# A change to a kernel

A Trainium2 kernel in raw Bass. Each change is traced through the code before it is run; then its result is given, and at the end why.

## The inputs

From the reference program:

~~~python
kernel_name = 'mk_decoder_postln_d2_seqx_r4_9d2732'
~~~

The reference program's inputs, by name, type and shape:

~~~text
x: float32 [4, 512, 256]
ctx_512: float32 [4, 1601, 128]
L0_attn_in_proj_weight: float32 [768, 256]
L0_attn_in_proj_bias: float32 [768]
L0_attn_out_proj_weight: float32 [256, 256]
L0_attn_out_proj_bias: float32 [256]
L0_xattn_Wq: float32 [256, 256]
L0_xattn_bq: float32 [256]
L0_xattn_Wk: float32 [128, 256]
L0_xattn_bk: float32 [256]
L0_xattn_Wv: float32 [128, 256]
L0_xattn_bv: float32 [256]
L0_ffn_w_router: float32 [16, 256]
L0_ffn_gate_up_proj: float32 [16, 256, 1024]
L0_ffn_down_proj: float32 [16, 512, 256]
L0_ffn_w_gate: float32 [512, 256]
L0_ffn_w_up: float32 [512, 256]
L0_ffn_w_down: float32 [256, 512]
L1_attn_wq_w: float32 [256, 256]
L1_attn_wq_b: float32 [256]
L1_attn_wk_w: float32 [256, 256]
L1_attn_wk_b: float32 [256]
L1_attn_wv_w: float32 [256, 256]
L1_attn_wv_b: float32 [256]
L1_attn_wo_w: float32 [256, 256]
L1_attn_wo_b: float32 [256]
L1_xattn_Wq: float32 [256, 256]
L1_xattn_bq: float32 [256]
L1_xattn_Wk: float32 [128, 256]
L1_xattn_bk: float32 [256]
L1_xattn_Wv: float32 [128, 256]
L1_xattn_bv: float32 [256]
L1_xattn_Wo: float32 [256, 256]
L1_xattn_bo: float32 [256]
L1_ffn_Wq: float32 [256, 256]
L1_ffn_routers: float32 [255, 256]
L1_ffn_leaf_keys: float32 [256, 256]
L1_ffn_leaf_values: float32 [256, 256]
L1_ffn_Wout_w: float32 [256, 256]
L1_ffn_Wout_b: float32 [256]
~~~

## The kernel

This version passes the check below. Parts that the changes do not touch are left out, as marked.

~~~python
from contextlib import ExitStack
import numpy as np
import concourse.bass as bass
from concourse import mybir
F32 = mybir.dt.float32
BF16 = mybir.dt.bfloat16
I32 = mybir.dt.int32
ALU = mybir.AluOpType
ACT = mybir.ActivationFunctionType
AX = mybir.AxisListType.X
P = 128
B, L, D = 4, 512, 256
N = B * L
T = N // P
TB = L // P
# ... lines 16 to 19 left out
E, F = 16, 512
# ... lines 21 to 24 left out
G = 4
# ... lines 26 to 38 left out
ETILES = (N - E) // P + E
# ... lines 40 to 46 left out
class Tail:
    def __init__(self, env, c, name, banks, tiles, kc, behind=0, inputs=True, copied=False, slots=None, scaled=False):
        self.env, self.tiles, self.kc, self.banks, self.behind = env, tiles, kc, banks, behind
# ... lines 50 to 53 left out
        sb, sem = env.alloc(c)
# ... lines 55 to 74 left out
        self.s_xT = sem(name + "_xT")
# ... lines 76 to 79 left out
    def free(self, engine, sem, c, ring=None):
# ... lines 81 to 88 left out
    def turn(self, pe, ps, i, src):
        for k in range(KD):
            at = (k * self.tc + i) * P
            last = pe.transpose(ps[:, at:at + P], src[:, k * P:(k + 1) * P], self.env.ident)
        return last
    def pe_in(self, pe, c, nat, ready):
        self.free(pe, self.s_cT, c, self.slots[0])
        if self.shared and c > self.behind:
            pe.wait_ge(self.s_xT, c - self.behind)
# ... lines 98 to 173 left out
    def pe_out(self, pe, c):
        pe.wait_ge(self.s_xn, c + 1)
        self.free(pe, self.s_xT, c, self.slots[2])
# ... lines 177 to 179 left out
    def act_out(self, act, c):
# ... lines 181 to 187 left out
        last.then_inc(self.s_xT, 1)
# ... lines 189 to 198 left out
class Split:
    def __init__(self, env, c, name, width, bias, dst, slots, ring, rope=None, width_of=None, homes=None):
        self.env, self.width, self.bias, self.dst, self.rope, self.ring = env, width, bias, dst, rope, ring
# ... lines 202 to 205 left out
        sb, sem = env.alloc(c)
# ... lines 207 to 267 left out
    def sp_out(self, sp, n):
        sp.wait_ge(self.s_lo, n + 1)
        for dst, parts in zip(self.dst(n), self.slots(n)):
            for s0, slots, j, same in slot_runs(parts):
                src = self.parts[:, n % self.ring, j:j + (1 if same else slots), 0:self.width_of(n)]
                if same:
                    src = src.to_broadcast([P, slots, self.width_of(n)])
                to = dst if len(parts) == 1 else dst[:, s0:s0 + slots, :]
                sp.dma_start(to, src).then_inc(self.s_out[n % self.ring], 16)
# ... lines 277 to 283 left out
        self.env = env
        sb, sem = env.alloc(c)
# ... lines 286 to 313 left out
        self.env = env
        sb, sem = env.alloc(c)
# ... lines 316 to 350 left out
                           ALU.subtract).then_inc(self.s_lo, 1)
    def sp_out(self, sp, n):
        k0, k1 = WholeKeys.cut(n)
        sp.wait_ge(self.s_lo, n + 1)
        sp.dma_start(self.env.kx[n // 2 * P:(n // 2 + 1) * P, :, k0:k1],
                     self.parts[:, n % 2, :, 0:k1 - k0]).then_inc(self.s_out[n % 2], 16)
    def sp_end(self, sp):
        for u in range(2):
            sp.wait_ge(self.s_out[u], 16 * WholeKeys.PIECES // 2)
class Values:
    def __init__(self, env, c, name, items, dst):
        self.env, self.items, self.dst = env, items, dst
        sb, sem = env.alloc(c)
        self.v = sb(name + "_v", [P, 2, 4, H * VW], F32)
        self.s_zero = sem(name + "_zero")
        self.s_ones = sem(name + "_ones")
        self.s_full = sem(name + "_vfull")
        self.s_v = sem(name + "_v")
        self.s_out = [sem(f"{name}_vout{u}") for u in range(2)]
        self.sent = [0, 0]
        self.sent_before = []
        for n, (b, kts, rows) in enumerate(items):
            self.sent_before.append(self.sent[n % 2])
            self.sent[n % 2] += 16 * len(kts)
    def init(self, engine):
        v = self.v[:, :, :, :].rearrange("p u k (h w) -> p (u k h) w", w=VW)
        engine.memset(v[:, :, HD + 1:VW], 0.0).then_inc(self.s_zero, 1)
        engine.wait_ge(self.s_zero, 1)
        engine.memset(v[:, :, HD:HD + 1], 1.0).then_inc(self.s_ones, 1)
    def act_copy(self, act, n, ps):
        b, kts, rows = self.items[n]
        k = len(kts)
        if n == 0:
            act.wait_ge(self.s_ones, 1)
        act.wait_ge(self.s_full, n + 1)
        if n >= 2:
            act.wait_ge(self.s_out[n % 2], self.sent_before[n])
        out = self.v[0:rows, n % 2, 0:k, :].rearrange("p k (h w) -> p (k h) w", w=VW)[:, :, 0:HD]
        act.activation(out, ps[0:rows, 0:k * D].rearrange("p (h d) -> p h d", d=HD), ACT.Copy).then_inc(self.s_v, 1)
    def sp_out(self, sp, n):
        b, kts, rows = self.items[n]
        sp.wait_ge(self.s_v, n + 1)
        for i, kt in enumerate(kts):
            sp.dma_start(self.dst[b * G:(b + 1) * G, kt * P:kt * P + rows, :].rearrange("g p n -> p g n"),
                         self.v[0:rows, n % 2, i, :].rearrange("p (g n) -> p g n", g=G)).then_inc(self.s_out[n % 2], 16)
    def sp_end(self, sp):
        for u in range(2):
            sp.wait_ge(self.s_out[u], self.sent[u])
def l0_attn(nc, env):
    w, PS = env.w, env.PS
    W3 = 3 * D
    tiles = lambda c: [s * TB + c for s in range(B)]
    PAIRS = 4 * TB
    vitems = [(b, kts, ctx_rows(kts[-1])) for b in range(B) for kts in ((0, 1, 2, 3), (4, 5, 6, 7), (8, 9, 10, 11), (12,))]
    assert PAIRS == len(vitems) == WholeKeys.PIECES
    V_PS = PS[:, 4 * BANK:6 * BANK]
    K_PS = PS[:, 6 * BANK:8 * BANK]
    Q_BANK = lambda c, s: 4 if c == 0 and s % 2 else 0
    PAIRS_AFTER = (((0,), (), (1,), ()), ((2,), (3,), (), (4,)), ((5,), (6,), (7,), (8,)), ((9,), (10, 11), (12, 13), (14, 15)))
    with ExitStack() as c_:
        sb, sem = env.alloc(c_)
        tail = Tail(env, c_, "t0", (2, 0, 2), tiles, KD, copied=True)
        keys = WholeKeys(env, c_)
        val = Values(env, c_, "xv", vitems, env.vx)
        qkv = sb("qkv", [P, 2, B, W3], F32)
        prod = sb("prod", [P, 2, B, D], F32)
        half = sb("half", [P, 2, D], F32)
        sc = sb("sc", [P, B, B, H], F32)
        mx = sb("mx", [P, B, H], F32)
        ex = sb("ex", [P, B, B, H], F32)
        sm = sb("sm", [P, B, H], F32)
        rs = sb("rs", [P, B, H], F32)
        cx = sb("cx", [P, 2, B, D], F32)
        zt = sb("zt", [P, D], F32)
        ones3 = sb("ones3", [3, P], BF16)
        bparts = sb("bparts", [3, W3], BF16)
        brow = sb("brow", [3, 2, W3], F32)
        bpart = sb("bpart", [3, 2, W3], BF16)
        s_const = sem("ld_const")
        s_xT = [sem(f"ld_xT{c}") for c in range(TB)]
# ... lines 431 to 436 stand in the diff
        s_zd = sem("zero_dram", keep=True)
        s_bp = sem("a0_bparts")
        s_ps = sem("a0_ps")
        s_qkv = sem("a0_qkv")
        s_sh = sem("a0_shift")
        s_ex = sem("a0_exp")
        s_dve = sem("a0_dve")
        s_cx = sem("a0_cx")
        s_used = sem("a0_used")
        s_bkb = sem("c0_bkb")
        s_wps = sem("c0_wps")
        s_cps = sem("c0_cps")
        bkb = sb("bkb", [P, KD, P], F32)
        W_PS, C_PS = PS[:, 6 * BANK:7 * BANK], PS[:, 7 * BANK:8 * BANK]
        LOADS_C = 16 * (len(env.loads["c"]) + 1)
        ZR = 8
# ... lines 453 to 460 stand in the diff
                                     ).then_inc(s_xT[c], 16)
                for b in range(B):
                    sp.dma_start(env.ctxT[:, b * CTX:(b + 1) * CTX], env.d["ctxT"][:, b * CTX:(b + 1) * CTX]).then_inc(s_c[b], 16)
                    if b == 0:
                        sp.dma_start(env.x[:, :, :], env.d["x"].rearrange("(t p) n -> p t n", p=P)).then_inc(s_x, 16)
                sp.dma_start(env.cf[:, CF_FIRST:CF], env.d["cf"][:, CF_FIRST:CF]).then_inc(s_wc, 16)
                for p in range(PAIRS):
                    keys.sp_out(sp, p)
                    val.sp_out(sp, p)
                keys.sp_end(sp)
                val.sp_end(sp)
                sp.wait_ge(s_wc, 16 * (len(env.loads["c"]) + 1))
                sp.wait_ge(s_zd, 16 * -(-ETILES // ZR))
            @block.tensor
            def _(pe):
                def project(c, s):
                    n = c * B + s
                    if c >= 1:
                        pe.wait_ge(s_qkv, n)
                    elif n >= 2:
                        pe.wait_ge(s_qkv, n - 1)
                    if s == 0:
                        pe.wait_ge(s_xT[c], 16 * KD)
                    if s == 2 and c >= 2:
                        pe.wait_ge(tail.s_pr, c - 1)
                    t = s * TB + c
                    bank = lambda e: (Q_BANK(c, s) + e) * BANK
                    for e in range(2):
                        o = PS[:, bank(e):bank(e) + W3 // 2]
                        cols = slice(e * W3 // 2, (e + 1) * W3 // 2)
                        for k in range(KD):
                            pe.matmul(o, env.xT[:, k, t * P:(t + 1) * P], w["a0_in"][:, k, cols],
                                      start=(k == 0), stop=False)
                    if n == 0:
                        pe.wait_ge(s_bp, 1)
                    for e in range(2):
                        last = pe.matmul(PS[:, bank(e):bank(e) + W3 // 2], ones3[:, :],
                                         bparts[:, e * W3 // 2:(e + 1) * W3 // 2], start=False, stop=True)
                    last.then_inc(s_ps, 1)
                def pair(p):
                    b, m = divmod(p // 2, KD)
                    if p % (2 * KD) == 0:
                        pe.wait_ge(s_c[b], 16)
                    if p >= 1:
                        pe.wait_ge(keys.s_k, p)
                    k0, k1 = WholeKeys.cut(p)
                    for q in range(k0, k1, BANK):
                        e = min(q + BANK, k1)
                        last = pe.matmul(K_PS[:, q - k0:e - k0], w["x_wk"][:, m * P:(m + 1) * P],
                                         env.ctxT[:, b * CTX + q:b * CTX + e], start=True, stop=True)
                    last.then_inc(keys.s_full, 1)
                    vb, kts, rows = vitems[p]
                    pe.wait_ge(s_c[vb], 16)
                    if p >= 1:
                        pe.wait_ge(val.s_v, p)
                    for j, kt in enumerate(kts):
                        last = pe.matmul(V_PS[0:rows, j * D:(j + 1) * D],
# ... lines 518 to 527 stand in the diff
                def output(c, read):
                    pe.wait_ge(s_qkv, read)
                    tail.pe_proj(pe, c, lambda k: w["a0_out"][:, k, :])
                def matrices():
                    pe.wait_ge(s_wc, LOADS_C)
                    pe.wait_ge(keys.s_k, PAIRS)
                    for m in range(KD):
                        for k in range(KD):
                            pe.matmul(W_PS[:, m * CD:(m + 1) * CD], w["c0_wqT"][:, k, m * P:(m + 1) * P], w["c0_wkT"][:, k, :],
                                      start=(k == 0), stop=(k == KD - 1))
                    for k in range(KD):
                        last = pe.matmul(W_PS[:, KD * CD:KD * CD + 1], w["c0_wkT"][:, k, :], w["c0_bq"][:, k:k + 1],
                                         start=(k == 0), stop=(k == KD - 1))
                    last.then_inc(s_wps, 1)
                    pe.wait_ge(s_bkb, 1)
                    for k in range(KD):
                        pe.matmul(C_PS[:, 0:D], bkb[:, k, :], w["c0_wqT"][:, k, :], start=(k == 0), stop=(k == KD - 1))
                    for k in range(KD):
                        last = pe.matmul(C_PS[:, D:D + 1], bkb[:, k, :], w["c0_bq"][:, k:k + 1],
                                         start=(k == 0), stop=(k == KD - 1))
                    last.then_inc(s_cps, 1)
                for c in range(TB):
                    ahead = c + 1 < TB
                    if ahead:
                        project(c + 1, 0)
                    for p in PAIRS_AFTER[c][0]:
                        pair(p)
                    if c >= 1:
                        into(c - 1)
                    if ahead:
                        project(c + 1, 1)
                    if c >= 1:
                        output(c - 1, B * (c + 1) + 2 if ahead else B * TB)
                    for p in PAIRS_AFTER[c][1]:
                        pair(p)
                    if ahead:
                        project(c + 1, 2)
                    for p in PAIRS_AFTER[c][2]:
                        pair(p)
                    if c >= 1:
                        tail.pe_out(pe, c - 1)
                    if ahead:
                        project(c + 1, 3)
                    for p in PAIRS_AFTER[c][3]:
                        pair(p)
                into(TB - 1)
                output(TB - 1, B * TB)
                matrices()
                tail.pe_out(pe, TB - 1)
# ... lines 577 to 583 stand in the diff
                act.activation(env.cb[:, :], env.cf[:, 0:P], ACT.Copy)
                def read(c, s):
                    act.wait_ge(s_ps, c * B + s + 1)
                    if c >= 2 and s == 0:
                        act.wait_ge(s_used, c - 1)
                    act.activation(qkv[:, c % 2, s, :].rearrange("p (e n) -> p e n", e=2),
                                   PS[:, Q_BANK(c, s) * BANK:(Q_BANK(c, s) + 2) * BANK].rearrange("p (e n) -> p e n", e=2)[:, :, 0:W3 // 2],
                                   ACT.Copy).then_inc(s_qkv, 1)
                def pair(p):
                    if p == 0:
                        act.wait_ge(s_wa, 16 * (len(env.loads["a"]) - 2))
                    keys.act_copy(act, p, K_PS[:, 0:WholeKeys.width(p)], w["x_bk"][:, p // 2 % KD:p // 2 % KD + 1])
                    val.act_copy(act, p, V_PS)
                for s in range(B):
                    read(0, s)
                for c in range(TB):
                    ahead = c + 1 < TB
                    if ahead:
                        read(c + 1, 0)
                    for p in PAIRS_AFTER[c][0]:
                        pair(p)
                    if c >= 1:
                        tail.act_in(act, c - 1)
                    if ahead:
                        read(c + 1, 1)
                    if c >= 1:
                        tail.act_proj(act, c - 1)
                    act.wait_ge(s_sh, c + 1)
                    act.activation(ex[:, :, :, :].rearrange("p a b h -> p (a b h)"),
                                   sc[:, :, :, :].rearrange("p a b h -> p (a b h)"), ACT.Exp,
                                   scale=SCALE).then_inc(s_ex, 1)
                    for p in PAIRS_AFTER[c][1]:
                        pair(p)
                    if ahead:
                        read(c + 1, 2)
                    for p in PAIRS_AFTER[c][2]:
                        pair(p)
                    if c >= 1:
                        tail.act_out(act, c - 1)
                    if ahead:
                        read(c + 1, 3)
                    for p in PAIRS_AFTER[c][3]:
                        pair(p)
                tail.act_in(act, TB - 1)
                tail.act_proj(act, TB - 1)
                act.wait_ge(s_wps, 1)
                act.activation(env.wf[:, :], W_PS[:, 0:KD * CD + 1], ACT.Copy)
                tail.act_out(act, TB - 1)
            @block.gpsimd
            def _(pool):
                pool.memset(zt[:, :], 0.0).then_inc(s_zt, 1)
                pool.memset(env.mhalf, -0.5)
                val.init(pool)
                pool.wait_ge(s_zt, 1)
                pool.wait_ge(s_x, 16)
                for i in range(0, ETILES, ZR):
                    n = min(ZR, ETILES - i)
                    pool.dma_start(env.xg[i * P:(i + n) * P, :].rearrange("(a p) n -> p a n", p=P),
                                   zt[:, :].unsqueeze(1).to_broadcast([P, n, D])).then_inc(s_zd, 16)
                pool.wait_ge(s_wa, 16 * (len(env.loads["a"]) - 2))
                for c in range(TB):
                    tail.pool_residual(pool, c, lambda t: w["a0_bout"])
                    if c >= 1:
                        tail.pool_rstd(pool, c - 1)
                tail.pool_rstd(pool, TB - 1)
            @block.vector
            def _(dve):
                steps = [0]
                def link(ins):
                    steps[0] += 1
                    ins.then_inc(s_dve, 1)
                    dve.wait_ge(s_dve, steps[0])
                def attend(c):
                    v5 = qkv[:, c % 2, :, :].rearrange("p s (h n) -> p s h n", n=3 * HD)
                    dve.wait_ge(s_qkv, B * (c + 1))
                    for s in range(B):
                        pr = prod[:, s % 2, :, :].rearrange("p t (h d) -> p t h d", d=HD)
                        link(dve.tensor_tensor(pr, v5[:, s, :, 0:HD].unsqueeze(1).to_broadcast([P, B, H, HD]),
                                               v5[:, :, :, HD:2 * HD], ALU.mult))
                        last = dve.tensor_reduce(sc[:, s, :, :].rearrange("p t h -> p (t h)"),
                                                 prod[:, s % 2, :, :].rearrange("p t (h d) -> p (t h) d", d=HD), AX, ALU.add)
                    link(last)
                    link(dve.tensor_reduce(mx[:, :, :], sc[:, :, :, :].rearrange("p s t h -> p s h t"), AX, ALU.max))
                    dve.tensor_tensor(sc[:, :, :, :], sc[:, :, :, :],
                                      mx[:, :, :].unsqueeze(2).to_broadcast([P, B, B, H]),
                                      ALU.subtract).then_inc(s_sh, 1)
                    if c >= 1:
                        tail.dve_add(dve, c - 1)
                        tail.dve_norm(dve, c - 1)
                    dve.wait_ge(s_ex, c + 1)
                    link(dve.tensor_reduce(sm[:, :, :], ex[:, :, :, :].rearrange("p s t h -> p s h t"), AX, ALU.add))
                    link(dve.reciprocal(rs[:, :, :], sm[:, :, :]))
                    link(dve.tensor_tensor(ex[:, :, :, :], ex[:, :, :, :],
                                           rs[:, :, :].unsqueeze(2).to_broadcast([P, B, B, H]), ALU.mult))
                    if c >= 2:
                        dve.wait_ge(tail.s_cT_ps, c - 1)
                    for s in range(B):
                        pr = prod[:, s % 2, :, :].rearrange("p t (h d) -> p t h d", d=HD)
                        m = dve.tensor_tensor(pr, ex[:, s, :, :].unsqueeze(3).to_broadcast([P, B, H, HD]),
                                              v5[:, :, :, 2 * HD:3 * HD], ALU.mult)
                        if s == B - 1:
                            m.then_inc(s_used, 1)
                            dve.wait_ge(s_used, c + 1)
                        else:
                            link(m)
                        link(dve.tensor_tensor(half[:, :, :], prod[:, s % 2, 0:2, :], prod[:, s % 2, 2:4, :], ALU.add))
# ... lines 690 to 702 stand in the diff
                                         ALU.mult, ALU.add).then_inc(s_bp, 1)
                for c in range(TB):
                    attend(c)
                dve.wait_ge(s_wc, LOADS_C)
                dve.tensor_copy(bkb[:, :, :], w["c0_bk"].unsqueeze(2).to_broadcast([P, KD, P])).then_inc(s_bkb, 1)
                tail.dve_add(dve, TB - 1)
                tail.dve_norm(dve, TB - 1)
                dve.wait_ge(s_cps, 1)
                dve.tensor_copy(env.crow[:, :], C_PS[:, 0:D + 1])
def l0_xattn(nc, env):
    w, PS = env.w, env.PS
    S_PS = PS[:, 0:4 * BANK]
    P_PS = PS[:, 4 * BANK:6 * BANK]
    M_PS = PS[:, 6 * BANK:7 * BANK]
    O_PS = PS[:, 7 * BANK:8 * BANK]
    env.logits = M_PS[:, P:P + T * E]
    with ExitStack() as c_:
        sb, sem = env.alloc(c_)
        ctx_sb = sb("ctx_sb", [P, B, CT, CD], F32)
        kp = KeyParts(env, c_)
        PIECES = WholeKeys.PIECES
        pieces_at = lambda t: (t - 1,) if 1 <= t <= PIECES else ()
        assert PIECES <= T
        wf, crow = env.wf, env.crow
        byc = sb("byc", [P, T, D], F32)
        cx = sb("cx0", [P, T], F32)
        qk = sb("qk", [P, N], F32)
        pr = sb("pr", [P, 2, CTX], F32)
        pT = sb("pT", [P, 2, CT, P], F32)
        zT = sb("zT", [P, 2, P], F32)
        mxs = sb("mxs", [P, T], F32)
        cq = sb("cq", [P, T], F32)
        top = sb("top", [P, T], F32)
        nb = sb("nb", [P, T], F32)
        rsum = sb("rsum", [P, T], F32)
        rinv = sb("rinv", [P, T], F32)
        r = sb("r0", [P, 2, D], F32)
        st = sb("st0", [P, 6], F32)
        mv = sb("mv0", [P, 2], F32)
        ve = sb("ve0", [P, 1], F32)
        rstd = sb("rstd0", [P, 1], F32)
        s_c = [sem(f"c0_ctx{b}") for b in range(B)]
        s_fps = sem("c0_fps")
        s_f = sem("c0_f")
        s_cq = sem("c0_cq")
        s_sps = sem("c0_sps")
        s_mx = sem("c0_mx")
        s_nb = sem("c0_nb")
        s_pr = sem("c0_pr")
        s_pps = sem("c0_pps")
        s_pTa = sem("c0_pTa")
        s_pTd = sem("c0_pTd")
        s_zps = sem("c0_zps")
        s_z = sem("c0_z")
        s_ops = sem("c0_ops")
        s_xb = sem("c0_xb")
        s_dve = sem("c0_dve")
        s_r = sem("c0_r")
        s_ve = sem("c0_ve")
        s_rstd = sem("c0_rstd")
        s_xn = sem("c0_xn")
        s_xps = sem("c0_xps")
        s_xT = sem("c0_xT")
        env.s_fw = sem("f_w")
        ROUNDS = ((0, 8), (8, CT))
        SPLIT = BANK // P
        bank = lambda n: PS[:, n * BANK:(n + 1) * BANK]
        with nc.Block() as block:
            @block.sync
            def _(sp):
                full = (CT - 1) * P
                for n in range(2):
                    kp.sp_load(sp, n)
                for b in range(B):
                    sp.dma_start(ctx_sb[:, b, 0:CT - 1, :],
                                 env.d["ctx"][b, 0:full, :].rearrange("(k p) n -> p k n", p=P)).then_inc(s_c[b], 16)
                    sp.dma_start(ctx_sb[0:ctx_rows(CT - 1), b, CT - 1, :], env.d["ctx"][b, full:CTX, :]).then_inc(s_c[b], 16)
                for dst, src in env.loads["f"]:
                    sp.dma_start(dst, src).then_inc(env.s_fw, 16)
                for n in range(PIECES):
# ... lines 783 to 787 left out
            def _(pe):
# ... lines 789 to 836 left out
                def logits(t):
                    pe.wait_ge(s_xT, t + 1)
# ... lines 839 to 841 left out
                def project(t):
                    pe.wait_ge(s_z, t + 1)
                    if t >= 1:
                        pe.wait_ge(s_xT, t)
# ... lines 846 to 871 left out
            def _(act):
# ... lines 873 to 889 left out
                for t in range(T + 3):
                    if 1 <= t <= T:
                        turned(t - 1, 0)
                    if t >= 3:
                        act.wait_ge(s_xps, t - 2)
                        act.activation(env.xT[:, :, (t - 3) * P:(t - 2) * P],
                                       O_PS[:, D:2 * D].rearrange("p (k n) -> p k n", k=KD), ACT.Copy).then_inc(s_xT, 1)
# ... lines 897 to 972 left out
def l0_ffn(nc, env, hb):
    w, PS = env.w, env.PS
    R = 3
    with ExitStack() as c_:
        sb, sem = env.alloc(c_)
# ... lines 978 to 1003 left out
        def shared_pe(pe, n, halves=range(2)):
            c, f = items[n]
            if n == 0:
                pe.wait_ge(env.s_fw, 16 * len(env.loads["f"]))
# ... lines 1008 to 1031 left out
        with ExitStack() as c2:
# ... lines 1033 to 1071 left out
            with nc.Block() as block:
                @block.sync
                def _(sp):
# ... lines 1075 to 1089 left out
                    for dst, src in env.loads["1"]:
                        sp.dma_start(dst, src).then_inc(s_l1, 16)
# ... lines 1092 to 1105 left out
                    sp.wait_ge(s_l1, 16 * len(env.loads["1"]))
# ... lines 1107 to 1272 left out
def combine_and_prepare(nc, env, hT, xs, slot, hb):
# ... lines 1274 to 1281 left out
    with ExitStack() as c_:
        _, sem = env.alloc(c_)
# ... lines 1284 to 1290 left out
        def dst(n):
# ... lines 1292 to 1295 left out
        sp_ = Split(env, c_, "sqk", L, bias, dst, lambda n: [SLOTS[blocks[n][1]]], 4, homes=lambda n: HOMES[blocks[n][1]],
# ... lines 1297 to 1309 left out
        with nc.Block() as block:
# ... lines 1311 to 1330 left out
            def _(pe):
                pe.sem_inc(tail.s_proj, DONE)
                for c in range(STEPS):
# ... lines 1334 to 1338 left out
                    for n in blocks_at(c):
                        b, name, m = blocks[n]
                        if m == 0:
                            pe.wait_ge(tail.s_xT, TB // 2 * (b + 1))
# ... lines 1343 to 1355 left out
                    for n in units_at(c):
                        if n == 0:
                            pe.wait_ge(tail.s_r, CHUNKS)
                            pe.wait_ge(tail.s_xT, CHUNKS)
# ... lines 1360 to 1421 left out
    def __init__(self, env, c, name, NK, causal, qp, kp, vp, Q=None):
# ... lines 1423 to 1430 left out
        sb, sem = env.alloc(c)
# ... lines 1432 to 1465 left out
class LaterQueries:
    def __init__(self, env, tail, split):
        self.env, self.tail, self.split = env, tail, split
    def ps(self, n):
        return self.env.PS[:, n % 4 * BANK:(n % 4 + 1) * BANK]
    def project(self, pe, n, out, ks=range(KD)):
        env, (b, m) = self.env, divmod(n, KD)
        pe.wait_ge(self.tail.s_xT, TB // 2 * (b + 1))
# ... lines 1474 to 1495 left out
class FirstMaxima:
# ... lines 1497 to 1499 left out
        self.env, self.hb = env, hb
# ... lines 1501 to 1510 left out
        tile, to, width = base(h), place(h, 0), (qt + 1) * P
# ... lines 1512 to 1514 left out
    def dve_unit(self, dve, n):
        h, qt = CAUSAL_UNITS[n]
        dve.wait_ge(self.s_1, n + 1)
        src, col, width = self.bank(n), h % 2 * G * TB // 2 + h // 2 * TB, (qt + 1) * P
        dve.tensor_tensor_reduce(src[:, 0:width], src[:, 0:width], self.env.later[:, L - width:L], 1.0, -3e38,
                                 ALU.add, ALU.max, self.hb.mx[:, 0, col + qt:col + qt + 1]).then_inc(self.s_1free, 1)
def heads_loop(nc, env, name, hb, OT, keys=None, queries=None):
# ... lines 1522 to 1527 left out
    by = lambda g: mx[:, g % 2, :].rearrange("p (o c) -> p o c", o=2)
# ... lines 1529 to 1560 left out
    with ExitStack() as c:
        sb, sem = env.alloc(c)
# ... lines 1563 to 1592 left out
        with nc.Block() as block:
# ... lines 1594 to 1828 left out
            def _(dve):
                def unit(g, n):
                    h, qt, e = units[n]
                    dve.wait_ge(s_1, at(g, n) + 1)
                    src = bank(at(g, n))
                    col = h % 2 * COLS // 2 + h // 2 * TB
                    if qt is None:
                        dve.tensor_reduce(part[:, g % 2, col:col + TB, e], src[:, 0:TB * LEFT].rearrange("p (t k) -> p t k", t=TB),
                                          AX, ALU.max).then_inc(s_1free, 1)
                    elif causal:
                        k1 = (qt + 1) * P
                        dve.tensor_tensor_reduce(src[:, 0:k1], src[:, 0:k1], env.later[:, L - k1:L], 1.0, -3e38,
                                                 ALU.add, ALU.max, mx[:, g % 2, col + qt:col + qt + 1]).then_inc(s_1free, 1)
                    else:
                        dve.tensor_reduce(part[:, g % 2, col + qt, e:e + 1], src[:, 0:cut[e + 1] - cut[e]], AX, ALU.max).then_inc(s_1free, 1)
# ... lines 1844 to 1879 left out
def heads_tail(nc, env, name, OT, here, later_, hb=None):
# ... lines 1881 to 1885 left out
    with ExitStack() as c_:
        sb, sem = env.alloc(c_)
# ... lines 1888 to 1906 left out
        with nc.Block() as block:
# ... lines 1908 to 1993 left out
            if queries:
                @block.sync
                def _(sp):
# ... lines 1997 to 2000 left out
                    for dst, src in env.loads["d"]:
                        sp.dma_start(dst, src).then_inc(s_wd, 16)
# ... lines 2003 to 2009 left out
                    sp.wait_ge(s_wd, 16 * len(env.loads["d"]))
    return later if queries else None
def l1_out(nc, env, OT, wo):
# ... lines 2013 to 2015 left out
    DEPTH = 8
    OUT, GATES, LEAVES, TREE, LAST = 2, 3, 4, 5, 6
    STEPS = CHUNKS + LAST + 1
    with ExitStack() as c_:
        sb, sem = env.alloc(c_)
# ... lines 2021 to 2043 left out
        with nc.Block() as block:
            @block.tensor
            def _(pe):
# ... lines 2047 to 2053 left out
                def gates(c):
                    pe.wait_ge(proj.s_xT, c + 1)
# ... lines 2056 to 2129 left out
            def _(dve):
# ... lines 2131 to 2144 left out
                def leaves(c):
# ... lines 2146 to 2149 left out
                    for level in range(1, DEPTH):
                        n = 1 << level
                        dst = leaf[:, c % 2, :, :] if level == DEPTH - 1 else lp[:, level % 2, :, 0:2 * n]
                        last = dve.tensor_tensor(dst.rearrange("p t (n e) -> p t n e", e=2),
                                                 above.unsqueeze(3).to_broadcast([P, 2, n, 2]),
                                                 og[:, c % 2, :, n - 1:2 * n - 1, :], ALU.mult)
                        above = dst
# ... lines 2157 to 2190 left out
CF_FIRST = 3 * P + 2 * E + ETILES
# ... lines 2192 to 2196 left out
    "x_wq": (D, D, "1"), "x_wo": (D, D, "1"),
    "d_wq": (D, D, "d"), "d_rT": (D, D - 1, "d"), "d_lvT": (D, D, "d"), "d_woT": (D, D, "d"),
}
ROWS = {"a0_bout": "a", "c0_bv": "c", "s_bo": "1", "x_bo": "1", "d_bout": "d"}
COLS = {"x_bk": "a", "c0_bq": "c", "c0_bk": "c", "s_bq": "1", "s_bk": "1", "x_bq": "1", "s_bv": "1", "x_bv": "1"}
def build(nc, d):
    env = Env()
    env.d = d
    with ExitStack() as ctx:
        layer_sems = []
        def alloc(c):
            def sb(name, shape, dt):
                return c.enter_context(nc.sbuf_tensor(name, shape, dt))
            def sem(name, keep=False):
                handle = nc.alloc_semaphore(name)
                if not keep:
                    layer_sems.append(handle)
                return handle
            return sb, sem
        def next_layer():
            with nc.Block() as block:
                @block.sync
                def _(sp):
                    numbers = sorted(handle.num for handle in layer_sems)
                    first = numbers[0]
                    for n, number in enumerate(numbers):
                        if n + 1 == len(numbers) or numbers[n + 1] != number + 1:
                            sp.sem_clear(range(first, number + 1))
                            first = numbers[n + 1] if n + 1 < len(numbers) else None
            for handle in layer_sems:
                nc.release_semaphore(handle)
            layer_sems.clear()
        env.alloc, env.next_layer = alloc, next_layer
        sb, sem = alloc(ctx)
        scratch = lambda name, shape, dt: nc.dram_tensor(name, shape, dt, kind="Internal").ap()
        env.kw = scratch("kw", (B * D, CTX), F32)
        env.kx = scratch("kx", (B * D, 3, CTX), BF16)
        env.qx = scratch("qx", (2, B * H * HALF, L), BF16)
        env.vx = scratch("vx", (GROUPS, CTX, G * VW), F32)
        env.ks = scratch("ks", (B * D * len(SLOTS["k"]), L), BF16)
        env.qs = scratch("qs", (B * D * len(SLOTS["q"]), L), BF16)
        env.vs = scratch("vs", (GROUPS, L, G * VW), F32)
        env.xg = scratch("xg", (ETILES * P, D), F32)
        env.yg = scratch("yg", (ETILES * P, D), F32)
        env.xg_t = env.xg.rearrange("(j p) n -> j p n", p=P)
        env.yg_t = env.yg.rearrange("(j p) n -> j p n", p=P)
        env.gu_t, env.dn_t = d["f_gu"], d["f_dn"]
        psum = ctx.enter_context(nc.psum_tensor("psum", [P, 8 * BANK], F32))
        env.PS = psum[:, :]
        env.x = sb("x_sb", [P, T, D], F32)
        env.xT = sb("xT_sb", [P, KD, N], F32)
        env.cf = sb("cf_sb", [P, CF], F32)
        env.cb = sb("cb_sb", [P, P], BF16)
        mh = sb("mhalf", [P, TB], F32)
        env.mhalf = mh[:, :]
        at = 0
        parts = []
        for n in (P, P, P, E, E, ETILES, L, L, L, L):
            parts.append(env.cf[:, at:at + n])
            at += n
        env.ident, env.tri, env.ones, env.iota16, env.thr16, env.iota32, env.cos, env.sin, env.sin_neg, env.later = parts
        env.identb = env.cb[:, :]
        env.w, env.loads = {}, {"a": [], "c": [], "f": [], "1": [], "d": []}
        def weights(layer, c, region=None):
            sbw, _ = alloc(c)
            used = 0
            for name, (k, n, l) in MATS.items():
                if l == layer:
                    if k == P:
                        t = sbw(name + "_sb", [P, n], F32)
                        env.w[name] = t[:, :]
                        env.loads[layer].append((t[:, :], d[name]))
                    else:
                        if region is None:
                            t = sbw(name + "_sb", [P, k // P, n], F32)
                        else:
                            t = region[:, used:used + k // P * n].rearrange("p (k n) -> p k n", n=n)
                            used += k // P * n
                        env.w[name] = t
                        env.loads[layer].append((t[:, :, :], d[name].rearrange("(k p) n -> p k n", p=P)))
# ... lines 2277 to 2283 stand in the diff
                    env.w[name] = t[:, :]
                    env.loads[layer].append((t[:, :], d[name].partition_broadcast(P)))
            for name, l in COLS.items():
                if l == layer:
                    t = sbw(name + "_sb", [P, KD], F32)
                    env.w[name] = t[:, :]
                    env.loads[layer].append((t[:, :], d[name]))
        big = sb("big_weights", [P, 3 * KD * F], F32)
        weights("f", ctx, big)
        with ExitStack() as c0:
            sbc, _ = alloc(c0)
            ctxT_sb = sbc("ctxT_sb", [CD, B * CTX], F32)
            env.ctxT = ctxT_sb
            env.wf = sbc("wf", [P, KD * CD + 1], F32)
            env.crow = sbc("crow", [P, D + 1], F32)
            weights("c", c0)
            with ExitStack() as c1:
                weights("a", c1)
                l0_attn(nc, env)
            l0_xattn(nc, env)
        weights("1", ctx)
        stacks = lambda a: lambda g, half, odd: a[half].rearrange("(g h r) n -> g r h n", g=GROUPS, r=HALF)[g][:, odd:G:2, :]
        kx_part = lambda g, j, odd: env.kx.rearrange("(g h d) j n -> j g d h n", g=GROUPS, d=HD)[j][g][:, odd:G:2, :]
        def slots(a, name):
            rows = a.rearrange("(b r g h) l -> b g r h l", b=B, g=H // G, h=G)
            def rows_of(g, half, odd):
                first = HD * FIRST_SLOT[name][half]
                return rows[g // (H // G)][g % (H // G)][first:first + HALF, odd:G:2, :]
            return rows_of
        sa = HeadBuffers(env, ctx, "sa", L, True, slots(env.qs, "q"), slots(env.ks, "k"), env.vs)
        later_keys = l0_ffn(nc, env, sa)
        weights("d", ctx, big)
        with ExitStack() as c1:
            sb1, _ = alloc(c1)
            OT = sb1("OT", [P, GROUPS, L], F32)
            heads_loop(nc, env, "sa", sa, OT, keys=later_keys)
            with ExitStack() as c2:
                xa = HeadBuffers(env, c2, "xa", CTX, False, stacks(env.qx), kx_part, env.vx, Q=sa.Q)
                later = heads_tail(nc, env, "t3", OT, "s", "x", xa)
                heads_loop(nc, env, "xa", xa, OT, queries=later)
            l1_out(nc, env, OT, env.w["x_wo"])
def constants():
    f = np.zeros((P, CF), np.float32)
    i = np.arange(P)
    at = 0
    def put(a):
        nonlocal at
        f[:, at:at + a.shape[1]] = a
        at += a.shape[1]
    put(np.eye(P, dtype=np.float32))
    put((i[:, None] < i[None, :]).astype(np.float32))
    put(np.ones((P, P), np.float32))
    put(np.tile(np.arange(E, dtype=np.float32), (P, 1)))
    put(np.tile(P * np.arange(E, dtype=np.float32), (P, 1)))
    put(np.tile(np.arange(ETILES, dtype=np.float32), (P, 1)))
    frac = (2 * np.arange(HD // 2) / HD).astype(np.float32)
    scale = np.power(np.float32(2500), frac).astype(np.float32)
    angle = np.arange(L).astype(np.float32)[None, :] / scale[:, None]
    cos, sin = np.cos(angle).astype(np.float32), np.sin(angle).astype(np.float32)
    for table in (cos, sin, -sin):
        put(np.repeat(table, 2 * P // HD, axis=0))
    put(np.where(i[:, None] >= np.arange(P - L, P)[None, :], 0.0, -1e30).astype(np.float32))
    return f
def kernel(**inputs):
    import concourse.bacc as bacc
    from concourse.bass_utils import run_bass_kernel_spmd
    a = {k: np.asarray(v) for k, v in inputs.items()}
    c = np.ascontiguousarray
    cols = lambda v: c(v.reshape(KD, P).T)
    halves = np.arange(D).reshape(H, 2, HD // 2).transpose(1, 2, 0).reshape(-1)
    cf = constants()
    arrays = {
        "x": c(a["x"].reshape(N, D)), "xT": c(a["x"].reshape(N, D).T), "ctx": c(a["ctx_512"]),
        "ctxT": c(a["ctx_512"].reshape(B * CTX, CD).T), "cf": cf,
        "a0_in": c(a["L0_attn_in_proj_weight"].T), "a0_bin": c(a["L0_attn_in_proj_bias"]),
        "a0_out": c(a["L0_attn_out_proj_weight"].T), "a0_bout": c(a["L0_attn_out_proj_bias"]),
        "c0_wqT": c(a["L0_xattn_Wq"].T), "c0_bq": cols(a["L0_xattn_bq"]), "c0_wkT": c(a["L0_xattn_Wk"].T),
        "c0_bk": cols(a["L0_xattn_bk"]), "c0_wv": c(a["L0_xattn_Wv"]), "c0_bv": c(a["L0_xattn_bv"]),
        "f_router": c(a["L0_ffn_w_router"].T), "f_gu": c(a["L0_ffn_gate_up_proj"]), "f_dn": c(a["L0_ffn_down_proj"]),
        "f_wg": c(a["L0_ffn_w_gate"].T), "f_wu": c(a["L0_ffn_w_up"].T), "f_wd": c(a["L0_ffn_w_down"].T),
# ... lines 2364 to 2380 left out
~~~

## The check

Each version is built for the chip and then run in the instruction-level simulator with its race detector on. The run must end, and the outputs must be finite and agree with the reference within bounds. A version can fail by a data race, a semaphore race, a deadlock, NaN or inf, wrong values, a read of memory that it has not written, or a refusal by the build. The simulator fills memory that was never written with NaN and refuses most reads of bytes that still belong to an earlier tile. The race detector takes semaphore waits and drains, with what follows from them, as order. Queue order serves between TensorE's matmuls and transposes, except in the row-tile case below; on another engine it does not order a compute instruction's write after an earlier compute instruction's read, whatever the distance. It also counts as data races, when nothing orders them, two engines on one PSUM bank and 32-partition quadrant, reads included; two matmuls from different row tiles of one tiling mode into one bank and quadrant; and two Pool instructions in which different Q7 cores both read or both write the same 16 partitions, the cores being counted from each operand's start partition. A wait on an engine's compute instruction covers its earlier compute instructions. Most reads of SBUF or PSUM bytes last written under another tensor's name are refused, padding included.

## Change 1, to the kernel above

~~~diff
--- before.py
+++ after.py
@@ -431,6 +431,7 @@
         s_x = sem("ld_x")
         s_c = [sem(f"ld_ctx{b}") for b in range(B)]
         s_w0 = sem("ld_w0")
+        s_bin = sem("ld_bin")
         s_wa = sem("ld_wa")
         s_wc = sem("ld_wc")
         s_zt = sem("zero_tile")
@@ -453,8 +454,10 @@
         with nc.Block() as block:
             @block.sync
             def _(sp):
-                sp.dma_start(env.cf[:, 0:CF_FIRST], env.d["cf"][:, 0:CF_FIRST]).then_inc(s_const, 16)
                 for c in range(TB):
+                    if c == 1:
+                        sp.dma_start(env.cf[:, 0:CF_FIRST], env.d["cf"][:, 0:CF_FIRST]).then_inc(s_const, 16)
+                        sp.wait_ge(s_const, 16)
                     for k in range(KD):
                         sp.dma_start(env.xT[:, k, :].rearrange("p (s c n) -> p s c n", s=B, c=TB)[:, :, c, :],
                                      env.d["xT"].rearrange("(k p) (s c n) -> k c p s n", p=P, s=B, c=TB)[k][c]
@@ -518,10 +521,10 @@
                                          env.ctxT[:, vb * CTX + kt * P:vb * CTX + kt * P + rows], w["x_wv"],
                                          start=True, stop=True)
                     last.then_inc(val.s_full, 1)
-                pe.wait_ge(s_const, 16)
-                pe.wait_ge(s_w0, 16 * 2)
+                pe.wait_ge(s_w0, 16)
                 for s in range(B):
                     project(0, s)
+                pe.wait_ge(s_const, 16)
                 pe.wait_ge(s_wa, 16 * (len(env.loads["a"]) - 2))
                 def into(c):
                     tail.pe_in(pe, c, lambda i: cx[:, c % 2, i, :], lambda i: pe.wait_ge(s_cx, c + 1))
@@ -577,7 +580,9 @@
             @block.scalar
             def _(act):
                 for n, (dst, src) in enumerate(env.loads["a"]):
-                    act.dma_start(dst, src).then_inc(s_wa if n >= 2 else s_w0, 16)
+                    if n == 2:
+                        act.wait_ge(s_const, 16)
+                    act.dma_start(dst, src).then_inc((s_bin, s_w0, s_wa)[min(n, 2)], 16)
                 for dst, src in env.loads["c"]:
                     act.dma_start(dst, src).then_inc(s_wc, 16)
                 act.wait_ge(s_const, 16)
@@ -690,13 +695,13 @@
                         last = dve.tensor_tensor(cx[:, c % 2, s, :], half[:, 0, :], half[:, 1, :], ALU.add)
                     last.then_inc(s_cx, 1)
                 b3 = w["a0_bin"]
-                dve.wait_ge(s_w0, 16 * 2)
-                dve.wait_ge(s_const, 16)
                 dve.memset(ones3[:, :], 1.0)
+                dve.wait_ge(s_bin, 16)
                 link(dve.tensor_copy(bpart[:, 0, :], b3))
                 link(dve.tensor_tensor(brow[:, 0, :], b3, bpart[:, 0, :], ALU.subtract))
                 link(dve.tensor_copy(bpart[:, 1, :], brow[:, 0, :]))
                 link(dve.tensor_tensor(brow[:, 1, :], brow[:, 0, :], bpart[:, 1, :], ALU.subtract))
+                dve.wait_ge(s_const, 16)
                 link(dve.tensor_scalar(brow[:, 0, :], bpart[:, 0, :], env.ident[0:3, 0:1], None, ALU.mult))
                 link(dve.scalar_tensor_tensor(brow[:, 0, :], bpart[:, 1, :], env.ident[0:3, 1:2], brow[:, 0, :], ALU.mult, ALU.add))
                 dve.scalar_tensor_tensor(bparts[:, :], brow[:, 1, :], env.ident[0:3, 2:3], brow[:, 0, :],
@@ -2277,7 +2282,7 @@
             if layer == "a":
                 t = sbw("a0_bin_sb", [3, 3 * D], F32)
                 env.w["a0_bin"] = t[:, :]
-                env.loads[layer].insert(1, (t[:, :], d["a0_bin"].partition_broadcast(3)))
+                env.loads[layer].insert(0, (t[:, :], d["a0_bin"].partition_broadcast(3)))
             for name, l in ROWS.items():
                 if l == layer:
                     t = sbw(name + "_sb", [P, D], F32)
~~~

### Trace

1. The hunks in order.
 - Semaphores: adds `s_bin = sem("ld_bin")`.
 - SP: the load of `env.cf[:, 0:CF_FIRST]` moves from before the loop to the start of trip c=1, followed by `sp.wait_ge(s_const, 16)`. It touches `env.cf`, `s_const` and the timing of the later SP loads.
 - PE: `pe.wait_ge(s_w0, 16 * 2)` becomes 16, and `pe.wait_ge(s_const, 16)` moves below the four `project(0, s)`.
 - ACT: waits on `s_const` at n == 2. Load 0 increments `s_bin`, load 1 `s_w0`, the rest `s_wa`.
 - DVE: `ones3` memset comes first, then `s_bin` at 16 and four operations. The `s_const` wait moves before the first `tensor_scalar`, and the wait on `s_w0` goes.
 - `weights`: the `a0_bin` entry is inserted at index 0 instead of 1.

2. Which load is which? In `weights`, the MATS loop appends first, then the `layer == "a"` insert runs, then ROWS and COLS append. Before, the list was [first matrix, a0_bin, other matrices, rows, columns]. Now it is [a0_bin, first matrix, others]. The MATS lines for layer "a" are left out. The old PE code waited for `s_w0` at 32, covering loads 0 and 1 only, and then read `w["a0_in"]` in `project(0, 0)`. The wait on `s_wa` came after that projection, so the first matrix of a passing version must be `a0_in`. The new load 1 is therefore `a0_in`.

3. Semaphore totals. `(s_bin, s_w0, s_wa)[min(n, 2)]` gives n=0: `s_bin` 16; n=1: `s_w0` 16; n=2 and up: `s_wa`, len-2 loads of 16. The waits on `s_wa` by PE, ACT and Pool all ask for `16 * (len(env.loads["a"]) - 2)`, the full total. `s_bin` and `s_w0` each have one DMA and a wait for its full 16. A partial count cannot satisfy any of these, which matches the Trainium skill's DMA page: only the full 16 means that all data landed. The old sharing of `s_w0` by two DMAs is gone.

4. Does another reader of `a0_bin` lose its wait? In the printed code `b3 = w["a0_bin"]` is read only by the DVE `tensor_copy` and the first subtraction. Both follow `dve.wait_ge(s_bin, 16)`. PE does not read `a0_bin`; it reads `bparts`, after `pe.wait_ge(s_bp, 1)` at n == 0. Lowering its `s_w0` wait to 16 removes only the bias from its cover.

5. PE before `s_const`. `project(0, 0)` waits on `s_xT[0]` for `16 * KD`, reads `env.xT` at t = s*TB, all column block c=0, and reads `a0_in`. With s = 0..3 those are the four blocks that the c=0 loads bring, KD of them. None of these operands lies in `env.cf`. The bias matmul reads `ones3` and `bparts`, released by `s_bp`. The first PE use of `env.ident` is in `turn`, reached from `tail.pe_in` through `into(c - 1)` at c=1, after the moved `s_const` wait. `pair(0)` at c=0 reads `ctxT`, `x_wk` and `x_wv`, and comes after the `s_wa` wait, which still stands.

6. Is `ones3` ordered before the PE reads it? The memset carries no increment, but the last `scalar_tensor_tensor` on the same engine increments `s_bp` later. A wait on an engine's compute instruction covers its earlier compute instructions, so `s_bp` at 1 covers the memset. Its move ahead of the waits changes nothing in that order.

7. The DVE chain. Before `s_const`: bpart0 from b3; brow0 = b3 - bpart0; bpart1 from brow0; brow1 = brow0 - bpart1. None of these touches `env.ident`. Each is wrapped in `link`, which increments `s_dve` and waits for it, so each read follows its writer. Then `s_const`, then the two operations reading `env.ident[0:3, 0:1]` and `[0:3, 1:2]`, linked, then the last reading column 2. The overwrite of `brow[:, 0, :]` by `tensor_scalar` follows its linked readers. Four links precede the new wait position, and `steps` counts only links, so `s_dve` values stay 1 to 6.

8. Other readers of `env.cf`. ACT makes `env.cb` after its own `act.wait_ge(s_const, 16)`, which remains. Pool's printed code in this block names `env.mhalf`, `zt` and weights, not `env.cf`. The second part, `env.cf[:, CF_FIRST:CF]`, is still counted on `s_wc`, whose total `LOADS_C` is unchanged; its columns are disjoint from the first part. `s_const` still has one 16-increment, issued once, since c == 1 occurs once for TB = 4.

9. Can the new waits form a cycle? SP issues the c=0 `xT` loads (KD of them) without waiting, then `cf`, then waits for that DMA itself. The DMA needs no engine. ACT issues loads 0 and 1, then waits on `s_const`, which SP supplies without anything from ACT. ACT then issues the rest and the "c" loads and reaches `read(0, 0)`. PE `project(0, 0)` needs `s_w0` (ACT load 1), `s_xT[0]` and `s_bp`; DVE gives `s_bp` from `s_bin` and `s_const`. `project(0, 2)` needs `s_qkv` 1, given by ACT `read(0, 0)` after `s_ps` 1. `project(0, 3)` needs 2. No edge runs back to SP or to the two early loads. The later SP loads of `xT[1..3]`, `ctxT` and `x` only start later; their consumers hold waits `s_xT[c]`, `s_c[b]`, `s_x`.

10. Does the delay expose a reader that relied on timing? Pool waits `s_x` before the zero stores, while Pool's own use of `x` goes through `pool_residual`, left out but after that wait on Pool. The SP tail waits on keys, values, `s_wc` and `s_zd` stand as before.

11. The added semaphore. It is allocated with the layer's others and joins `layer_sems`. The hardware has 256; the count of live ones cannot be formed from the printed lines. `next_layer` sorts the numbers and splits ranges, so one more number does not upset it. The one DMA behind `s_bin` is waited for by DVE inside the block. The buffers and their allocation order are unchanged, since only a list position moves.

12. Legality: the moved loads keep their operands and queues; `partition_broadcast(3)` still fills `[3, 3 * D]`. No new operand appears.

13. Weighing: no fault was found. The riskiest new access is PE reading `a0_in` under `pe.wait_ge(s_w0, 16)`; it is closed by `insert(0, ...)` together with `(s_bin, s_w0, s_wa)[min(n, 2)]`, which put `a0_in` alone on `s_w0`. The version is expected to pass, with the live semaphore count as the small remaining doubt.

Verdict before the run: it passes the check (chance of passing: 95 in 100).

### Result

The version passed the check. It also gave the right result on a Trainium2 chip.

## Why change 1 passed

A near version failed with a semaphore race:

~~~text
SemaphoreRace: SP (I-56) waits for semaphore $124 ld_xT0 >= 16, which can be met by SP (I-52) (incremented it to 16) and also by SP (I-53) (incremented it to 32): on hardware the wait may pass after either.
~~~

From that version to this one:

~~~diff
--- before.py
+++ after.py
@@ -458,5 +458,5 @@
                     if c == 1:
                         sp.dma_start(env.cf[:, 0:CF_FIRST], env.d["cf"][:, 0:CF_FIRST]).then_inc(s_const, 16)
-                        sp.wait_ge(s_xT[0], 16)
+                        sp.wait_ge(s_const, 16)
                     for k in range(KD):
                         sp.dma_start(env.xT[:, k, :].rearrange("p (s c n) -> p s c n", s=B, c=TB)[:, :, c, :],
@@ -582,5 +582,5 @@
                 for n, (dst, src) in enumerate(env.loads["a"]):
                     if n == 2:
-                        act.wait_ge(s_xT[0], 16)
+                        act.wait_ge(s_const, 16)
                     act.dma_start(dst, src).then_inc((s_bin, s_w0, s_wa)[min(n, 2)], 16)
                 for dst, src in env.loads["c"]:
~~~

The easiest place to break was the pacing wait that SP and ACT now take before their later loads. This version waits with `sp.wait_ge(s_const, 16)` and `act.wait_ge(s_const, 16)`. Only one DMA increments `s_const`, the `cf` load issued once at `c == 1`, so 16 has one meaning: that load has landed.

The near version differs only in the awaited semaphore: `s_xT[0]` at 16. Trip c=0 issues KD loads that each add 16 to it. The message names two, I-52 reaching 16 and I-53 reaching 32, and says that on hardware the wait may pass after either. It names SP's wait; ACT's identical `act.wait_ge(s_xT[0], 16)` likely has the same fault.

The deciding rule is in the message: a wait must not be one that an increment it does not count can meet, being ordered neither after the wait nor after the increments that it counts. The Trainium skill's DMA page gives the ground: engines finish independently, so two DMAs in flight on one semaphore can fill a count together. PE stays sound because `project` waits for the full `16 * KD`.

The moved reads hold too: `insert(0, ...)` leaves `a0_in` alone on `s_w0`, the bias has `s_bin`, and DVE waits on `s_const` before `env.ident`. No chip run of the near version is shown; its early wait guarded pacing rather than the operands PE reads.

The trace in hindsight. Step 8 decided the point that the near version got wrong: "`s_const` still has one 16-increment, issued once". Step 3 closed the same question for `s_bin`, `s_w0` and `s_wa`, and step 9 showed that the new waits form no cycle. The recounts hold: `s_dve` reaches 6 over the bias chain (four links, then two), before `attend` adds its own, and `project(0, 2)` and `project(0, 3)` need `s_qkv` at 1 and 2. Step 2 inferred the first matrix because the MATS lines are left out, and step 5's weights `x_wk` and `x_wv` rest on the same lines. The result settles step 11's doubt over the semaphore count, and the chip run agrees.

To carry over. When a wait is added merely to pace DMA issue, count every DMA that increments its semaphore: wait for the full total, use a semaphore that a single DMA increments, or have each increment that the wait does not count ordered after the wait or after the increments that it counts.
